# A change to a kernel

A Trainium2 kernel in Tile for eight cores. Each change is traced through the code before it is run; then its result is given, and at the end why.

## The inputs

From the reference program:

~~~python
kernel_name = 'mk_seq_preln_d1_jaxref_r4_d279df'
_drawn_inputs = setup_float32
def setup_float32(seed: int=0):
    np.random.seed(seed)
    _w = jnp.asarray
    def _L0_attn_setup():
        import jax, jax.numpy as jnp
        import numpy as np
        N_HEADS = 16
        def _rope_tables(C, d_head):
            i = jnp.arange(d_head // 2, dtype=jnp.float32)
            theta = jnp.power(10000.0, -2.0 * (i - 1.0) / d_head)
            ang = jnp.arange(C, dtype=jnp.float32)[:, None] * theta[None, :]
            return (jnp.cos(ang), jnp.sin(ang))
        def _rotate(t, cos, sin):
            te, to = (t[..., 0::2], t[..., 1::2])
            re = te * cos - to * sin
            ro = te * sin + to * cos
            return jnp.stack([re, ro], axis=-1).reshape(t.shape)
        key = jax.random.key(0)
        k1, k2, k3 = jax.random.split(key, 3)
        B, C, D = (2, 512, 256)
        x = jax.random.normal(k1, (B, C, D), dtype=jnp.float32)
        Wqkv = jax.random.normal(k2, (D, 3 * D), dtype=jnp.float32) * 0.02
        Wout = jax.random.normal(k3, (D, D), dtype=jnp.float32) * 0.02
        bout = jnp.zeros((D,), dtype=jnp.float32)
        return {'x': x, 'Wqkv': Wqkv, 'Wout': Wout, 'bout': bout}
    _L0_attn_in = _L0_attn_setup()
    def _L0_ffn_setup():
        import jax, jax.numpy as jnp
        import numpy as np
        D_MODEL = 256
        EXPERT_DIM = 128
        N_EXPERTS = 8
        TOP_K = 2
        def _sq_relu(h):
            return jnp.square(jax.nn.relu(h))
        key = jax.random.key(0)
        ks = jax.random.split(key, 6)
        s = 0.02
        x = jax.random.normal(ks[0], (2, 512, D_MODEL), dtype=jnp.float32)
        Ws1 = jax.random.normal(ks[1], (D_MODEL, EXPERT_DIM), dtype=jnp.float32) * s
        Ws2 = jax.random.normal(ks[2], (EXPERT_DIM, D_MODEL), dtype=jnp.float32) * s
        W1 = jax.random.normal(ks[3], (N_EXPERTS, D_MODEL, EXPERT_DIM), dtype=jnp.float32) * s
        W2 = jax.random.normal(ks[4], (N_EXPERTS, EXPERT_DIM, D_MODEL), dtype=jnp.float32) * s
        Wr = jax.random.normal(ks[5], (D_MODEL, N_EXPERTS), dtype=jnp.float32) * s
        return {'x': x, 'Ws1': Ws1, 'Ws2': Ws2, 'W1': W1, 'W2': W2, 'Wr': Wr}
    _L0_ffn_in = _L0_ffn_setup()
    _d = {'L0_attn_x': _L0_attn_in['x'], 'L0_attn_Wqkv': _L0_attn_in['Wqkv'], 'L0_attn_Wout': _L0_attn_in['Wout'], 'L0_attn_bout': _L0_attn_in['bout'], 'L0_ffn_Ws1': _L0_ffn_in['Ws1'], 'L0_ffn_Ws2': _L0_ffn_in['Ws2'], 'L0_ffn_W1': _L0_ffn_in['W1'], 'L0_ffn_W2': _L0_ffn_in['W2'], 'L0_ffn_Wr': _L0_ffn_in['Wr']}
    _x0 = _d['L0_attn_x']
    _d['L0_attn_x'] = jax.random.normal(jax.random.fold_in(jax.random.key(0), 1), (8, 1024, 256), dtype=_x0.dtype)
    del _x0
    return _d
def setup_float32(seed=0):
    import zlib
    import numpy as np
    out = dict(_drawn_inputs(seed))
    spreads = {'L0_attn_bout': (0.0, 0.1)}
    factors = {}
    for name, (base, spread) in spreads.items():
        noise = np.random.default_rng([zlib.crc32(name.encode()), seed]).standard_normal(out[name].shape)
        drawn = base * np.exp(spread * noise) if base else spread * noise
        out[name] = jnp.asarray(drawn.astype(out[name].dtype))
    for name, factor in factors.items():
        out[name] = (out[name] * factor).astype(out[name].dtype)
    return out
def setup_inputs():
    return {k: jnp.asarray(v).astype(jnp.bfloat16) for k, v in setup_float32(0).items()}
~~~

## The kernel

This version passes the check below.

~~~python
import ml_dtypes
import numpy as np
from concourse import mybir, bass
import concourse.tile as tile
AF = mybir.ActivationFunctionType
ALU = mybir.AluOpType
ET = mybir.EngineType
F32 = mybir.dt.float32
BF = mybir.dt.bfloat16
C, D, H, DH, E, F = 1024, 256, 16, 16, 8, 128
CORES = ("core_a", "core_b", "hbm")
CHUNKS = [(0, 2), (2, 2), (4, 2), (6, 1), (7, 1)]
STREAM = [(0, 0), (1, 0), (0, 1), (0, 2), (0, 3), (1, 1), (1, 2), (1, 3)] + [(c, g) for c in (2, 3, 4) for g in range(4)]
BIG = 1.0e30
EPS = 1e-5
def input_shard_spec():
    return {"L0_attn_x": (CORES, None, None)}
def _tables():
    i = np.arange(DH // 2, dtype=np.float32)
    theta = np.power(np.float32(10000.0), np.float32(-2.0) * (i - np.float32(1.0)) / np.float32(DH)).astype(np.float32)
    ang = (np.arange(C, dtype=np.float32)[:, None] * theta[None, :]).astype(np.float32)
    cos, sin = np.cos(ang.astype(np.float64)), np.sin(ang.astype(np.float64))
    cs = np.zeros((32, C), np.float32)
    for d in range(DH):
        cs[d] = cos[:, d // 2]
        cs[16 + d] = (-1.0 if d % 2 == 0 else 1.0) * sin[:, d // 2]
    cs = np.tile(cs, (4, 1))
    ident = np.eye(128, dtype=np.float32)
    perm = np.zeros((128, 128), np.float32)
    for b in range(4):
        for j in range(16):
            perm[32 * b + j, 32 * b + j] = 1.0
            perm[32 * b + (j ^ 1), 32 * b + 16 + j] = 1.0
    r = np.arange(128)
    dup = ((r[:, None] // 32 == r[None, :] // 32) & (r[:, None] % 16 == r[None, :] % 16)).astype(np.float32)
    sel = np.zeros((128, 8, 128), np.float32)
    for e in range(8):
        sel[e, e, :] = -BIG
    bf = ml_dtypes.bfloat16
    small = np.concatenate([ident, perm, dup], axis=1).astype(bf)
    return small, cs.astype(bf), sel.reshape(128, -1)[:8].astype(bf)
def _rounds(q0, nq):
    segs = [("d", kt, q0, nq) for kt in range(8)]
    segs += [("n", kt, max(q0, kt), q0 + nq - max(q0, kt)) for kt in range(q0 + nq)]
    rounds, cur, used = [], [], 0
    for s in segs:
        if used + s[3] > 4:
            rounds.append((cur, used * 128))
            cur, used = [], 0
        cur.append(s + (used * 128,))
        used += s[3]
    rounds.append((cur, used * 128))
    return rounds
def kernel(tc, ins, outs):
    nc = tc.nc
    out = outs[0]
    small_n, cs_n, sel_n = _tables()
    small_d = nc.inline_tensor(small_n)
    cs_d = nc.inline_tensor(cs_n)
    sel_d = nc.inline_tensor(sel_n)
    x_d = ins["L0_attn_x"]
    with (
        tc.tile_pool(name="const", bufs=1) as cp,
        tc.tile_pool(name="exps", bufs=24) as ep,
        tc.tile_pool(name="work", bufs=2) as wp,
        tc.tile_pool(name="sc", bufs=3, space=bass.MemoryType.PSUM) as scp,
        tc.tile_pool(name="yb", bufs=1, space=bass.MemoryType.PSUM) as ybp,
        tc.tile_pool(name="ms", bufs=1, space=bass.MemoryType.PSUM) as msp,
        tc.manual_schedule(engines={ET.PE, ET.Activation, ET.DVE, ET.Pool}),
    ):
        x_sb = cp.tile([128, 8, D], BF, name="x_sb")
        xv = x_d[0].rearrange("(t p) d -> p t d", p=128)
        wqkv = cp.tile([128, 2, 3 * D], BF, name="wqkv")
        wv = ins["L0_attn_Wqkv"][:, :].rearrange("(k p) n -> p k n", p=128)
        small = cp.tile([128, 384], BF, name="small")
        cs = cp.tile([128, C], BF, name="cs")
        nc.sync.dma_start(out=x_sb[:, 0:2, :], in_=xv[:, 0:2, :])
        nc.scalar.dma_start(out=wqkv[:], in_=wv)
        nc.gpsimd.dma_start(out=small[:], in_=small_d[:, :])
        for t in range(1, 4):
            nc.sync.dma_start(out=x_sb[:, 2 * t:2 * t + 2, :], in_=xv[:, 2 * t:2 * t + 2, :])
        nc.sync.dma_start(out=cs[:], in_=cs_d[:, :])
        ident, perm, dup = small[:, 0:128], small[:, 128:256], small[:, 256:384]
        eps = cp.tile([128, 8], F32, name="eps")
        nc.vector.memset(eps[:], EPS)
        mhalf = cp.tile([128, 8], F32, name="mhalf")
        nc.vector.memset(mhalf[:], -0.5)
        warm = cp.tile([128, 8], F32, name="warm")
        nc.scalar.activation(warm[:], eps[:], AF.Exp)
        ones = cp.tile([128, 128], BF, name="ones")
        nc.vector.memset(ones[:], 1.0)
        nc.gpsimd.tensor_tensor(warm[:, 0:1], eps[:, 0:1], mhalf[:, 0:1], op=ALU.pow)
        def rstd_of(mv, n):
            ve = wp.tile([128, 8], F32, name="ve")
            nc.vector.tensor_scalar(ve[:, :n], mv[:, :n, 1], EPS, None, op0=ALU.add)
            rs = wp.tile([128, 8], F32, name="rs", bufs=4)
            nc.gpsimd.tensor_tensor(rs[:, :n], ve[:, :n], mhalf[:, :n], op=ALU.pow)
            return rs
        def stats(src, n):
            st = wp.tile([128, 2, 6], F32, name="st")
            mv = wp.tile([128, 2, 2], F32, name="mv", bufs=4)
            for j in range(n):
                nc.vector.bn_stats(st[:, j, :], src[:, j, :])
                nc.vector.bn_aggr(mv[:, j, :], st[:, j, :])
            return mv, rstd_of(mv, n)
        def norm(src, n, mr=None, second=None):
            mv, rs = mr or stats(src, n)
            xn = wp.tile([128, 2, D], BF, name="xn", bufs=4)
            for j in range(n):
                (second if second is not None and j else nc.vector).tensor_scalar(xn[:, j, :], src[:, j, :], mv[:, j, 0:1], rs[:, j:j + 1], op0=ALU.subtract, op1=ALU.mult)
            return xn
        raw = cp.tile([128, 4, 2, C], BF, name="raw")
        qp = cp.tile([128, 4, C], BF, name="qp")
        kp = cp.tile([128, 4, C], BF, name="kp")
        kd = cp.tile([128, 4, C], BF, name="kd")
        v = cp.tile([128, 8, H, 32], BF, name="v")
        xnT = cp.tile([128, 2, C], BF, name="xnT")
        kraw, qraw = raw[:, :, 1, :], raw[:, :, 0, :]
        def misc():
            return msp.tile([128, 512], F32, name="mst", tag="ms")
        wqk = cp.tile([128, 2, 2, H, 32], BF, name="wqk")
        def prep_wqk():
            for s in range(2):
                for k in range(2):
                    src = wqkv[:, k, s * D + 64:(s + 1) * D].rearrange("p (h i two) -> p h i two", h=12, two=2)
                    dst = wqk[:, s, k, 4:].rearrange("p h (b i two) -> p h b i two", b=2, two=2)
                    nc.gpsimd.tensor_copy(dst[:, :, 0].rearrange("p h i two -> p h (i two)"), src.rearrange("p h i two -> p h (i two)"))
                    nc.gpsimd.tensor_copy(dst[:, :, 1, :, 0], src[:, :, :, 1])
                    nc.gpsimd.tensor_copy(dst[:, :, 1, :, 1], src[:, :, :, 0])
        def proj_mm(g, s, c0, n, ps):
            for k in range(2):
                for r in range(4):
                    h = 4 * g + r
                    w = wqkv[:, k, s * D + h * 16:s * D + h * 16 + 32] if g == 0 else wqk[:, s, k, h, :]
                    nc.tensor.matmul(ps[32 * r:32 * r + 32, :n], w, xnT[:, k, c0:c0 + n], start=k == 0, stop=k == 1)
        def proj(g, s, hf):
            sl = slice(hf * 512, (hf + 1) * 512)
            ps = misc()
            proj_mm(g, s, hf * 512, 512, ps)
            nc.vector.tensor_copy(raw[:, g, s, sl], ps[:])
            if g:
                nc.vector.tensor_tensor((qp, kp)[s][:, g, sl], raw[:, g, s, sl], cs[:, sl], op=ALU.mult)
        def permute(g, s, c0, n):
            sl = slice(c0, c0 + n)
            ps = misc()
            nc.tensor.matmul(ps[:, :n], perm, raw[:, g, s, sl], start=True, stop=True)
            nc.vector.tensor_tensor((qp, kp)[s][:, g, sl], ps[:, :n], cs[:, sl], op=ALU.mult)
        def kdup(g, c0, n):
            sl = slice(c0, c0 + n)
            ps = misc()
            nc.tensor.matmul(ps[:, :n], dup, kp[:, g, sl], start=True, stop=True)
            nc.vector.tensor_copy(kd[:, g, sl], ps[:, :n])
        def vproj(t2):
            ps = misc()
            for j in range(2):
                t = t2 * 2 + j
                for k in range(2):
                    nc.tensor.matmul(ps[:, j * 256:(j + 1) * 256], xnT[:, k, t * 128:(t + 1) * 128], wqkv[:, k, 2 * D:], start=k == 0, stop=k == 1)
            nc.vector.tensor_copy(v[:, t2 * 2:t2 * 2 + 2, :, 0:16], ps[:].rearrange("p (t h d) -> p t h d", t=2, h=H))
        mr, xns = {}, {}
        def qstats(t):
            mr[t] = stats(x_sb[:, 2 * t:2 * t + 2, :], 2)
        def qnorm(t):
            xns[t] = norm(x_sb[:, 2 * t:2 * t + 2, :], 2, mr[t], nc.gpsimd if t else None)
        def quarter(t):
            xn = xns[t]
            tp = misc()
            tp = tp[:].bitcast(BF).rearrange("p (k t) -> p k t", k=4)
            for j in range(2):
                for k in range(2):
                    nc.tensor.transpose(tp[:, k, j * 128:(j + 1) * 128], xn[:, j, k * 128:(k + 1) * 128], ident)
            (nc.vector.tensor_copy if t else nc.scalar.copy)(xnT[:, :, t * 256:(t + 1) * 256], tp[:, 0:2, :])
            sl = slice(t * 256, (t + 1) * 256)
            if t == 0:
                ps = scp.tile([128, 2, 512], F32, name="sct", tag="sc")
                proj_mm(0, 1, 0, 256, ps[:, 0, :])
                proj_mm(0, 0, 0, 256, ps[:, 1, :])
                nc.vector.tensor_copy(raw[:, 0, 1, sl], ps[:, 0, 0:256])
                nc.scalar.copy(raw[:, 0, 0, sl], ps[:, 1, 0:256])
            else:
                ps = ybp.tile([128, 512], F32, name="ybt", tag="yb") if t < 3 else misc()
                proj_mm(0, 1, t * 256, 256, ps[:, 256:512])
                if t == 1:
                    proj_mm(0, 0, t * 256, 256, ps[:, 0:256])
                    nc.vector.tensor_copy(raw[:, 0, :, sl], ps[:].rearrange("p (s t) -> p s t", s=2))
                else:
                    nc.vector.tensor_copy(raw[:, 0, 1, sl], ps[:, 256:512])
        qstats(0)
        qstats(1)
        qnorm(0)
        quarter(0)
        qnorm(1)
        qstats(2)
        wout = cp.tile([128, 4, D], BF, name="wout")
        bout = cp.tile([1, D], BF, name="bout")
        w1 = cp.tile([128, 9, 2, F], BF, name="w1")
        w2 = cp.tile([128, 9, D], BF, name="w2")
        wr = cp.tile([128, 2, E], BF, name="wr")
        sel = cp.tile([8, 8, F], BF, name="sel")
        def late_loads():
            for r in range(4):
                nc.sync.dma_start(out=wout[32 * r:32 * r + 16, :, :], in_=ins["L0_attn_Wout"][:, :].rearrange("(g q p) n -> q p g n", g=4, q=4)[r])
            nc.sync.dma_start(out=bout[:], in_=ins["L0_attn_bout"][:].rearrange("(a n) -> a n", a=1))
            nc.sync.dma_start(out=wr[:], in_=ins["L0_ffn_Wr"][:, :].rearrange("(k p) e -> p k e", p=128))
            nc.sync.dma_start(out=sel[:], in_=sel_d[:, :].rearrange("p (e f) -> p e f", e=8))
            nc.sync.dma_start(out=w1[:, 0], in_=ins["L0_ffn_Ws1"][:, :].rearrange("(k p) f -> p k f", p=128))
            for e in range(8):
                nc.sync.dma_start(out=w1[:, 1 + e], in_=ins["L0_ffn_W1"][e].rearrange("(k p) f -> p k f", p=128))
            nc.sync.dma_start(out=w2[:, 0], in_=ins["L0_ffn_Ws2"][:, :])
            nc.sync.dma_start(out=w2[:, 1:], in_=ins["L0_ffn_W2"][:, :, :].rearrange("e p d -> p e d"))
        def memsets():
            nc.gpsimd.memset(v[:, :, :, 16:32], 0.0)
            nc.gpsimd.memset(wout[:], 0.0)
            prep_wqk()
            late_loads()
        P = lambda *a: lambda: proj(*a)
        jobs = [
            [lambda: quarter(1), lambda: qnorm(2), lambda: qstats(3)],
            [lambda: quarter(2), lambda: qnorm(3), memsets],
            [lambda: quarter(3)],
            [lambda: permute(0, 1, 0, 512)],
            [lambda: permute(0, 0, 0, 512)],
            [lambda: kdup(0, 0, 512)],
            [lambda: vproj(0)],
            [lambda: vproj(1)],
            [P(1, 1, 0)],
            [P(1, 0, 0)],
            [P(1, 1, 1)],
            [lambda: kdup(1, 0, 512)],
        ]
        for g in (2, 3):
            jobs += [[P(g, 1, 0)], [P(g, 0, 0)], [P(g, 1, 1)], [lambda g=g: kdup(g, 0, 512)]]
        jobs += [[P(0, 0, 1)], [lambda: permute(0, 0, 512, 512)], [lambda: permute(0, 1, 512, 512)], [lambda: kdup(0, 512, 512)]]
        for g in range(1, 4):
            jobs += [[P(g, 0, 1)], [lambda g=g: kdup(g, 512, 512)]]
        jobs += [[lambda: vproj(2)], [lambda: vproj(3)]]
        yn = cp.tile([128, 4, C], BF, name="yn")
        def scores(g, rnd):
            segs, used = rnd
            sc = [scp.tile([128, 2, 512], F32, name="sct", tag="sc") for _ in range(2)]
            for kind, kt, qt, n, c0 in segs:
                for r in range(4):
                    if kind == "d":
                        ks, qs, p = kraw, qraw, slice(32 * r, 32 * r + 16)
                    else:
                        ks, qs, p = kd, qp, slice(32 * r, 32 * r + 32)
                    nc.tensor.matmul(sc[r // 2][:, r % 2, c0:c0 + n * 128], ks[p, g, kt * 128:(kt + 1) * 128], qs[p, g, qt * 128:(qt + n) * 128], start=True, stop=True)
            ets = []
            for i in range(2):
                et = ep.tile([128, 2, 512], BF, name="et", tag="et")
                nc.scalar.activation(et[:, :, :used], sc[i][:, :, :used], AF.Exp, scale=0.25)
                for kind, kt, qt, n, c0 in segs:
                    if kind == "n" and kt == qt:
                        a = et[:, :, c0:c0 + 128]
                        nc.gpsimd.affine_select(out=a, in_=a, pattern=[[0, 2], [1, 128]], compare_op=ALU.is_ge, fill=0.0, base=0, channel_multiplier=-1)
                ets.append(et)
            return ets
        seen = set()
        dq = []
        def accumulate(c, g, rnd, ets, yb, last):
            q0, nq = CHUNKS[c]
            segs, used = rnd
            for m, (kind, kt, qt, n, c0) in enumerate(segs):
                for r in range(4):
                    rhs = ets[r // 2][:, r % 2, c0:c0 + n * 128]
                    o0 = (qt - q0) * 128 + (nq * 128 if kind == "d" else 0)
                    lhs = ones[:, 0:32] if kind == "d" else v[:, kt, 4 * g + r, :]
                    st = (c, g, r) not in seen
                    seen.add((c, g, r))
                    nc.tensor.matmul(yb[32 * r:32 * r + 32, o0:o0 + n * 128], lhs, rhs, start=st, stop=last and m == len(segs) - 1, skip_group_check=True)
        def finish(c, g, yb):
            q0, nq = CHUNKS[c]
            n = nq * 128
            ys = wp.tile([128, 512], F32, name="ys")
            rec = wp.tile([128, 256], F32, name="rec")
            nc.vector.tensor_copy(ys[:, :2 * n], yb[:, :2 * n])
            def norm_part(j):
                a = slice(j * 128, (j + 1) * 128)
                nc.vector.reciprocal(rec[:, a], ys[:, n + j * 128:n + (j + 1) * 128])
                nc.vector.tensor_tensor(yn[:, g, (q0 + j) * 128:(q0 + j + 1) * 128], ys[:, a], rec[:, a], op=ALU.mult)
            dq.extend([lambda j=j: norm_part(j) for j in range(nq)])
        def post(c):
            q0, nq = CHUNKS[c]
            tail = c == len(CHUNKS) - 1
            S = {}
            n = nq * 128
            def j_wout():
                S["x1"] = wp.tile([128, 2, D], F32, name="x1")
                ps = misc()
                for j in range(nq):
                    o = ps[:, j * 256:(j + 1) * 256]
                    nc.tensor.matmul(o, ones[0:1, :], bout[:, :], start=True, stop=False)
                    for g in range(4):
                        nc.tensor.matmul(o, yn[:, g, (q0 + j) * 128:(q0 + j + 1) * 128], wout[:, g, :], start=False, stop=g == 3)
                nc.vector.tensor_tensor(S["x1"][:, :nq, :].rearrange("p t d -> p (t d)"), ps[:, :nq * 256], x_sb[:, q0:q0 + nq, :].rearrange("p t d -> p (t d)"), op=ALU.add)
                S["xn"] = norm(S["x1"], nq)
            def j_xT():
                S["xT"] = wp.tile([128, 2, 256], BF, name="xT")
                ps = misc()[:].bitcast(BF).rearrange("p (k t) -> p k t", k=4)
                for j in range(nq):
                    for k in range(2):
                        nc.tensor.transpose(ps[:, k, j * 128:(j + 1) * 128], S["xn"][:, j, k * 128:(k + 1) * 128], ident)
                nc.vector.tensor_copy(S["xT"][:, :, :n], ps[:, 0:2, :n])
            def j_route():
                ps = misc()
                for j in range(nq):
                    for k in range(2):
                        nc.tensor.matmul(ps[:, j * 8:(j + 1) * 8], S["xT"][:, k, j * 128:(j + 1) * 128], wr[:, k, :], start=k == 0, stop=k == 1)
                lg = wp.tile([128, 2, 8], F32, name="lg")
                nc.vector.tensor_copy(lg[:, :nq, :].rearrange("p a b -> p (a b)"), ps[:, :nq * 8])
                mx = wp.tile([128, 2, 8], F32, name="mx")
                dd = wp.tile([128, 2], F32, name="dd")
                ee = wp.tile([128, 2], F32, name="ee")
                np1 = wp.tile([128, 2], F32, name="np1")
                nm = wp.tile([128, 2, 8], BF, name="nm")
                for j in range(nq):
                    nc.vector.max(mx[:, j, :], lg[:, j, :])
                nc.vector.tensor_tensor(dd[:, :nq], mx[:, :nq, 1], mx[:, :nq, 0], op=ALU.subtract)
                nc.scalar.activation(ee[:, :nq], dd[:, :nq], AF.Exp)
                nc.vector.tensor_scalar(np1[:, :nq], ee[:, :nq], 1.0, 1.0, op0=ALU.add, op1=ALU.is_gt)
                for j in range(nq):
                    nc.vector.tensor_scalar(nm[:, j, :], lg[:, j, :], mx[:, j, 0:1], np1[:, j:j + 1], op0=ALU.is_lt, op1=ALU.max)
                S["nm"] = nm
            def j_mask():
                ps = misc()[:].bitcast(BF)
                for j in range(nq):
                    nc.tensor.transpose(ps[0:8, j * 128:(j + 1) * 128], S["nm"][:, j, :], ident)
                S["mT"] = wp.tile([8, 256], BF, name="mT")
                nc.vector.tensor_copy(S["mT"][:, :n], ps[0:8, :n])
            def j_up(e0):
                if e0 == 0:
                    S["h"] = wp.tile([128, 9, 256], BF, name="h")
                ps = misc()
                ne = min(2 // nq, 9 - e0)
                for i in range(ne):
                    e = e0 + i
                    o = ps[:, i * n:(i + 1) * n]
                    for k in range(2):
                        nc.tensor.matmul(o, w1[:, e, k, :], S["xT"][:, k, :n], start=k == 0, stop=(k == 1 and e == 0))
                    if e:
                        nc.tensor.matmul(o, sel[:, e - 1, :], S["mT"][:, :n], start=False, stop=True)
                r = wp.tile([128, 512], BF, name="r")
                nc.vector.tensor_scalar(r[:, :ne * n], ps[:, :ne * n], 0.0, None, op0=ALU.max)
                rv = r[:, :ne * n].rearrange("p (e t) -> p e t", e=ne)
                nc.gpsimd.tensor_tensor(S["h"][:, e0:e0 + ne, :n], rv, rv, op=ALU.mult)
            def j_down(j, part):
                if j == 0 and part == 0:
                    S["o"] = cp.tile([128, nq, D], BF, name=f"o{q0}")
                if part == 0:
                    S["dp"] = misc()
                ps = S["dp"]
                for e in ((0, 1, 2, 3, 4), (5, 6, 7, 8))[part]:
                    nc.tensor.matmul(ps[:, 0:256], S["h"][:, e, j * 128:(j + 1) * 128], w2[:, e, :], start=e == 0, stop=e == 8)
                if part == 1:
                    nc.vector.tensor_tensor(S["o"][:, j, :], ps[:, 0:256], S["x1"][:, j, :], op=ALU.add)
            def j_send():
                ev = cp.tile([128, 8, nq, D], BF, name=f"ev{q0}")
                with tc.collective(replica_groups=[list(range(8))], shared_outs=[ev[:]], sems=1) as cc:
                    (recv,) = cc.sems
                    inc = cc.remote_dma_broadcast_einops(ev[:].rearrange("p r t d -> p r (t d)"), S["o"][:].rearrange("p t d -> p (t d)"), remote_sem=recv, repeat="R p f -> S p R f")
                    cc.wait_inc(recv, inc, acquire=[ev[:]])
                ov = out.rearrange("r (t p) d -> p r t d", p=128)
                for j in range(nq):
                    if tail:
                        nc.sync.dma_start(out=ov[:, 0:4, q0 + j, :], in_=ev[:, 0:4, j, :])
                        nc.scalar.dma_start(out=ov[:, 4:8, q0 + j, :], in_=ev[:, 4:8, j, :])
                    else:
                        nc.sync.dma_start(out=ov[:, :, q0 + j, :], in_=ev[:, :, j, :])
            def j_tail_wout_a():
                S["x1"] = wp.tile([128, 2, D], F32, name="x1")
                S["ps"] = misc()
                nc.tensor.matmul(S["ps"][:, 0:256], ones[0:1, :], bout[:, :], start=True, stop=False)
                for g in range(3):
                    nc.tensor.matmul(S["ps"][:, 0:256], yn[:, g, q0 * 128:(q0 + 1) * 128], wout[:, g, :], start=False, stop=False)
            def j_tail():
                ps = S["ps"]
                nc.tensor.matmul(ps[:, 0:256], yn[:, 3, q0 * 128:(q0 + 1) * 128], wout[:, 3, :], start=False, stop=True)
                nc.vector.tensor_tensor(S["x1"][:, 0, :], ps[:, :256], x_sb[:, q0, :], op=ALU.add)
                S["xn"] = norm(S["x1"], 1)
                j_xT()
                hps = [scp.tile([128, 2, 512], F32, name="sct", tag="sc") for _ in range(3)]
                S["h"] = wp.tile([128, 9, 256], BF, name="h")
                lp = msp.tile([128, 512], F32, name="mst", tag="ms")
                xT = S["xT"]
                for k in range(2):
                    nc.tensor.matmul(lp[:, 0:8], xT[:, k, 0:128], wr[:, k, :], start=k == 0, stop=k == 1)
                mx = wp.tile([128, 2, 8], F32, name="mx")
                ee = wp.tile([128, 2], F32, name="ee")
                np1 = wp.tile([128, 2], F32, name="np1")
                nm = wp.tile([128, 2, 8], BF, name="nm")
                nc.vector.max(mx[:, 0, :], lp[:, 0:8])
                nc.scalar.activation(ee[:, 0:1], mx[:, 0, 0:1], AF.Exp, bias=mx[:, 0, 1:2], scale=-1.0)
                nc.vector.tensor_scalar(np1[:, 0:1], ee[:, 0:1], 1.0, 1.0, op0=ALU.add, op1=ALU.is_gt)
                nc.vector.tensor_scalar(nm[:, 0, :], lp[:, 0:8], mx[:, 0, 0:1], np1[:, 0:1], op0=ALU.is_lt, op1=ALU.max)
                for e in range(9):
                    o = hps[e // 4][:, 0, (e % 4) * 128:(e % 4 + 1) * 128]
                    for k in range(2):
                        nc.tensor.matmul(o, w1[:, e, k, :], xT[:, k, :128], start=k == 0 and e % 4 == 0, stop=False, skip_group_check=True)
                mpt = ybp.tile([128, 512], F32, name="ybt", tag="yb")
                mp = mpt[:].bitcast(BF)
                nc.tensor.transpose(mp[0:8, 0:128], nm[:, 0, :], ident)
                mT = wp.tile([8, 256], BF, name="mT")
                nc.vector.tensor_copy(mT[:, :128], mp[0:8, :128])
                for e in range(1, 9):
                    o = hps[e // 4][:, 0, (e % 4) * 128:(e % 4 + 1) * 128]
                    nc.tensor.matmul(o, sel[:, e - 1, :], mT[:, :128], start=False, stop=True, skip_group_check=True)
                h = S["h"]
                for b, eng in ((0, "a"), (1, "v"), (2, "a")):
                    ne = min(4, 9 - 4 * b)
                    r = wp.tile([128, 512], BF, name="r")
                    if eng == "a":
                        nc.scalar.activation(r[:, :ne * 128], hps[b][:, 0, :ne * 128], AF.Relu)
                    else:
                        nc.vector.tensor_scalar(r[:, :ne * 128], hps[b][:, 0, :ne * 128], 0.0, None, op0=ALU.max)
                    rv = r[:, :ne * 128].rearrange("p (e t) -> p e t", e=ne)
                    nc.vector.tensor_tensor(h[:, 4 * b:4 * b + ne, :128], rv, rv, op=ALU.mult)
                j_down(0, 0)
                j_down(0, 1)
                j_send()
            if tail:
                return j_tail_wout_a, j_tail
            js = [[j] for j in (j_wout, j_xT, j_route, j_mask)]
            js += [[lambda e=e: j_up(e)] for e in range(0, 9, 2 // nq)]
            js += [[lambda j=j, p=p: j_down(j, p)] for j in range(nq) for p in range(2)]
            js += [[j_send]]
            return js
        avseq = []
        for c, g in STREAM:
            rs = _rounds(*CHUNKS[c])
            for i, rnd in enumerate(rs):
                avseq.append((c, g, i, rnd, i == 0, i == len(rs) - 1))
        first = [a for a in avseq if a[1] == 0 and a[0] < 2]
        dens = [a for a in first if a[2] < 4]
        scseq = dens + [a for a in first if a not in dens] + [a for a in avseq if a not in first]
        ybs, done = {}, {}
        LAST = len(CHUNKS) - 1
        tail_jobs = post(LAST)
        def drain():
            c, g, i, rnd, fst, last = avseq.pop(0)
            if fst:
                ybs[c, g] = ybp.tile([128, 512], F32, name="ybt", tag="yb")
            accumulate(c, g, rnd, done[c, g, i][1], ybs[c, g], last)
            if last:
                finish(c, g, ybs[c, g])
                if c == LAST and g == 2:
                    dq.append(lambda: jobs.append([tail_jobs[0]]))
                elif g == 3 and c < LAST:
                    dq.append(lambda: jobs.extend(post(c)))
        def ready(n):
            return avseq and avseq[0][:3] in done and done[avseq[0][:3]][0] <= n - 2
        def left(n):
            return sum(1 for s in scseq[n:] if s[0] == scseq[n][0])
        for n, (c, g, i, rnd, fst, last) in enumerate(scseq):
            done[c, g, i] = (n, scores(g, rnd))
            todo = list(jobs.pop(0)) if jobs else []
            if c >= 2 and jobs and len(jobs) > left(n):
                todo += jobs.pop(0)
            for j in todo[:-1]:
                j()
            if ready(n):
                drain()
            for j in todo[-1:]:
                j()
            if ready(n - 1):
                drain()
            if dq:
                dq.pop(0)()
        while jobs or dq:
            if jobs:
                for j in jobs.pop(0):
                    j()
            if dq:
                dq.pop(0)()
        while avseq:
            drain()
            while dq:
                dq.pop(0)()
        while jobs:
            for j in jobs.pop(0):
                j()
        tail_jobs[1]()
~~~

## The check

Each version is built for the chip and then run in the instruction-level simulator with its race detector on. The run must end, and the outputs must be finite and agree with the reference within bounds. A version can fail by a data race, a semaphore race, a deadlock, NaN or inf, wrong values, a read of memory that it has not written, or a refusal by the build. The simulator fills memory that was never written with NaN and refuses most reads of bytes that still belong to an earlier tile. Tile gives a tile its slot at its first write; tiles of one tag take their slots in the order in which the code first writes them, while other ready work may be reordered; a deadlock over slots is found when the kernel is built.

## Change 1, to the kernel above

~~~diff
--- before.py
+++ after.py
@@ -61,7 +61,7 @@
     x_d = ins["L0_attn_x"]
     with (
         tc.tile_pool(name="const", bufs=1) as cp,
-        tc.tile_pool(name="exps", bufs=24) as ep,
+        tc.tile_pool(name="exps", bufs=20) as ep,
         tc.tile_pool(name="work", bufs=2) as wp,
         tc.tile_pool(name="sc", bufs=3, space=bass.MemoryType.PSUM) as scp,
         tc.tile_pool(name="yb", bufs=1, space=bass.MemoryType.PSUM) as ybp,
@@ -75,8 +75,8 @@
         small = cp.tile([128, 384], BF, name="small")
         cs = cp.tile([128, C], BF, name="cs")
         nc.sync.dma_start(out=x_sb[:, 0:2, :], in_=xv[:, 0:2, :])
+        nc.scalar.dma_start(out=small[:], in_=small_d[:, :])
         nc.scalar.dma_start(out=wqkv[:], in_=wv)
-        nc.gpsimd.dma_start(out=small[:], in_=small_d[:, :])
         for t in range(1, 4):
             nc.sync.dma_start(out=x_sb[:, 2 * t:2 * t + 2, :], in_=xv[:, 2 * t:2 * t + 2, :])
         nc.sync.dma_start(out=cs[:], in_=cs_d[:, :])
@@ -162,7 +162,7 @@
             mr[t] = stats(x_sb[:, 2 * t:2 * t + 2, :], 2)
         def qnorm(t):
             xns[t] = norm(x_sb[:, 2 * t:2 * t + 2, :], 2, mr[t], nc.gpsimd if t else None)
-        def quarter(t):
+        def qT(t):
             xn = xns[t]
             tp = misc()
             tp = tp[:].bitcast(BF).rearrange("p (k t) -> p k t", k=4)
@@ -170,6 +170,7 @@
                 for k in range(2):
                     nc.tensor.transpose(tp[:, k, j * 128:(j + 1) * 128], xn[:, j, k * 128:(k + 1) * 128], ident)
             (nc.vector.tensor_copy if t else nc.scalar.copy)(xnT[:, :, t * 256:(t + 1) * 256], tp[:, 0:2, :])
+        def qP(t):
             sl = slice(t * 256, (t + 1) * 256)
             if t == 0:
                 ps = scp.tile([128, 2, 512], F32, name="sct", tag="sc")
@@ -178,18 +179,19 @@
                 nc.vector.tensor_copy(raw[:, 0, 1, sl], ps[:, 0, 0:256])
                 nc.scalar.copy(raw[:, 0, 0, sl], ps[:, 1, 0:256])
             else:
-                ps = ybp.tile([128, 512], F32, name="ybt", tag="yb") if t < 3 else misc()
+                ps = ybp.tile([128, 512], F32, name="ybt", tag="yb")
                 proj_mm(0, 1, t * 256, 256, ps[:, 256:512])
+                nc.vector.tensor_copy(raw[:, 0, 1, sl], ps[:, 256:512])
                 if t == 1:
                     proj_mm(0, 0, t * 256, 256, ps[:, 0:256])
-                    nc.vector.tensor_copy(raw[:, 0, :, sl], ps[:].rearrange("p (s t) -> p s t", s=2))
-                else:
-                    nc.vector.tensor_copy(raw[:, 0, 1, sl], ps[:, 256:512])
+                    nc.vector.tensor_copy(raw[:, 0, 0, sl], ps[:, 0:256])
         qstats(0)
         qstats(1)
         qnorm(0)
-        quarter(0)
+        qT(0)
         qnorm(1)
+        qP(0)
+        qT(1)
         qstats(2)
         wout = cp.tile([128, 4, D], BF, name="wout")
         bout = cp.tile([1, D], BF, name="bout")
@@ -215,9 +217,9 @@
             late_loads()
         P = lambda *a: lambda: proj(*a)
         jobs = [
-            [lambda: quarter(1), lambda: qnorm(2), lambda: qstats(3)],
-            [lambda: quarter(2), lambda: qnorm(3), memsets],
-            [lambda: quarter(3)],
+            [lambda: qP(1), lambda: qnorm(2), lambda: qT(2), lambda: qstats(3)],
+            [lambda: qP(2), lambda: qnorm(3), lambda: qT(3), memsets],
+            [lambda: qP(3)],
             [lambda: permute(0, 1, 0, 512)],
             [lambda: permute(0, 0, 0, 512)],
             [lambda: kdup(0, 0, 512)],
@@ -268,11 +270,25 @@
                     st = (c, g, r) not in seen
                     seen.add((c, g, r))
                     nc.tensor.matmul(yb[32 * r:32 * r + 32, o0:o0 + n * 128], lhs, rhs, start=st, stop=last and m == len(segs) - 1, skip_group_check=True)
+        recs = {}
+        def early_rec(c, g, yb):
+            nq = CHUNKS[c][1]
+            n = nq * 128
+            recs[c, g] = wp.tile([128, 256], F32, name="rec")
+            def part(j):
+                nc.vector.reciprocal(recs[c, g][:, j * 128:(j + 1) * 128], yb[:, n + j * 128:n + (j + 1) * 128])
+            dq.extend([lambda j=j: part(j) for j in range(nq)])
         def finish(c, g, yb):
             q0, nq = CHUNKS[c]
             n = nq * 128
+            yo = yn[:, g, q0 * 128:q0 * 128 + n]
+            if c:
+                while dq:
+                    dq.pop(0)()
+                nc.vector.tensor_tensor(yo, yb[:, 0:n], recs[c, g][:, :n], op=ALU.mult)
+                return
             ys = wp.tile([128, 512], F32, name="ys")
-            rec = wp.tile([128, 256], F32, name="rec")
+            rec = wp.tile([128, 256], F32, name="rec0")
             nc.vector.tensor_copy(ys[:, :2 * n], yb[:, :2 * n])
             def norm_part(j):
                 a = slice(j * 128, (j + 1) * 128)
@@ -367,59 +383,82 @@
                     else:
                         nc.sync.dma_start(out=ov[:, :, q0 + j, :], in_=ev[:, :, j, :])
             def j_tail_wout_a():
-                S["x1"] = wp.tile([128, 2, D], F32, name="x1")
-                S["ps"] = misc()
-                nc.tensor.matmul(S["ps"][:, 0:256], ones[0:1, :], bout[:, :], start=True, stop=False)
+                S["ps"] = ps = misc()
+                nc.tensor.matmul(ps[:, 0:256], ident, x_sb[:, q0, :], start=True, stop=False)
+                nc.tensor.matmul(ps[:, 0:256], ones[0:1, :], bout[:, :], start=False, stop=False)
                 for g in range(3):
-                    nc.tensor.matmul(S["ps"][:, 0:256], yn[:, g, q0 * 128:(q0 + 1) * 128], wout[:, g, :], start=False, stop=False)
+                    nc.tensor.matmul(ps[:, 0:256], yn[:, g, q0 * 128:(q0 + 1) * 128], wout[:, g, :], start=False, stop=False)
             def j_tail():
-                ps = S["ps"]
-                nc.tensor.matmul(ps[:, 0:256], yn[:, 3, q0 * 128:(q0 + 1) * 128], wout[:, 3, :], start=False, stop=True)
-                nc.vector.tensor_tensor(S["x1"][:, 0, :], ps[:, :256], x_sb[:, q0, :], op=ALU.add)
-                S["xn"] = norm(S["x1"], 1)
-                j_xT()
+                x1 = S["ps"][:, 0:256]
+                nc.tensor.matmul(x1, yn[:, 3, q0 * 128:(q0 + 1) * 128], wout[:, 3, :], start=False, stop=True)
+                st = wp.tile([128, 2, 6], F32, name="st")
+                mv = wp.tile([128, 2, 2], F32, name="mv", bufs=4)
+                nc.vector.bn_stats(st[:, 0, :], x1)
+                nc.vector.bn_aggr(mv[:, 0, :], st[:, 0, :])
+                xc = wp.tile([128, 2, D], BF, name="xn", bufs=4)
+                nc.vector.tensor_scalar(xc[:, 0, :], x1, mv[:, 0, 0:1], None, op0=ALU.subtract)
+                rs = rstd_of(mv, 1)
                 hps = [scp.tile([128, 2, 512], F32, name="sct", tag="sc") for _ in range(3)]
-                S["h"] = wp.tile([128, 9, 256], BF, name="h")
-                lp = msp.tile([128, 512], F32, name="mst", tag="ms")
-                xT = S["xT"]
+                tp = hps[0][:, 1, :].bitcast(BF)
                 for k in range(2):
-                    nc.tensor.matmul(lp[:, 0:8], xT[:, k, 0:128], wr[:, k, :], start=k == 0, stop=k == 1)
+                    nc.tensor.transpose(tp[:, k * 128:(k + 1) * 128], xc[:, 0, k * 128:(k + 1) * 128], ident)
+                xT = wp.tile([128, 2, 256], BF, name="xT")
+                nc.vector.tensor_copy(xT[:, :, 0:128], tp[:, 0:256].rearrange("p (k t) -> p k t", k=2))
+                r2 = wp.tile([128, 2], F32, name="r2")
+                lp = hps[1][:, 1, 0:8]
+                for k in range(2):
+                    nc.tensor.matmul(lp, xT[:, k, 0:128], wr[:, k, :], start=k == 0, stop=k == 1)
                 mx = wp.tile([128, 2, 8], F32, name="mx")
+                dd = wp.tile([128, 2], F32, name="dd")
                 ee = wp.tile([128, 2], F32, name="ee")
                 np1 = wp.tile([128, 2], F32, name="np1")
                 nm = wp.tile([128, 2, 8], BF, name="nm")
-                nc.vector.max(mx[:, 0, :], lp[:, 0:8])
-                nc.scalar.activation(ee[:, 0:1], mx[:, 0, 0:1], AF.Exp, bias=mx[:, 0, 1:2], scale=-1.0)
+                nc.vector.max(mx[:, 0, :], lp)
+                nc.vector.tensor_scalar(dd[:, 0:1], mx[:, 0, 1:2], mx[:, 0, 0:1], rs[:, 0:1], op0=ALU.subtract, op1=ALU.mult)
+                nc.scalar.activation(ee[:, 0:1], dd[:, 0:1], AF.Exp)
                 nc.vector.tensor_scalar(np1[:, 0:1], ee[:, 0:1], 1.0, 1.0, op0=ALU.add, op1=ALU.is_gt)
-                nc.vector.tensor_scalar(nm[:, 0, :], lp[:, 0:8], mx[:, 0, 0:1], np1[:, 0:1], op0=ALU.is_lt, op1=ALU.max)
-                for e in range(9):
+                nc.vector.tensor_scalar(nm[:, 0, :], lp, mx[:, 0, 0:1], np1[:, 0:1], op0=ALU.is_lt, op1=ALU.max)
+                nc.vector.tensor_tensor(r2[:, 0:1], rs[:, 0:1], rs[:, 0:1], op=ALU.mult)
+                def up(e):
                     o = hps[e // 4][:, 0, (e % 4) * 128:(e % 4 + 1) * 128]
                     for k in range(2):
                         nc.tensor.matmul(o, w1[:, e, k, :], xT[:, k, :128], start=k == 0 and e % 4 == 0, stop=False, skip_group_check=True)
-                mpt = ybp.tile([128, 512], F32, name="ybt", tag="yb")
-                mp = mpt[:].bitcast(BF)
+                def mask(e):
+                    o = hps[e // 4][:, 0, (e % 4) * 128:(e % 4 + 1) * 128]
+                    nc.tensor.matmul(o, sel[:, e - 1, :], mT[:, :128], start=False, stop=True, skip_group_check=True)
+                h = wp.tile([128, 9, 256], BF, name="h")
+                for e in range(7):
+                    up(e)
+                mp = hps[2][:, 1, :].bitcast(BF)
                 nc.tensor.transpose(mp[0:8, 0:128], nm[:, 0, :], ident)
                 mT = wp.tile([8, 256], BF, name="mT")
                 nc.vector.tensor_copy(mT[:, :128], mp[0:8, :128])
-                for e in range(1, 9):
-                    o = hps[e // 4][:, 0, (e % 4) * 128:(e % 4 + 1) * 128]
-                    nc.tensor.matmul(o, sel[:, e - 1, :], mT[:, :128], start=False, stop=True, skip_group_check=True)
-                h = S["h"]
-                for b, eng in ((0, "a"), (1, "v"), (2, "a")):
-                    ne = min(4, 9 - 4 * b)
-                    r = wp.tile([128, 512], BF, name="r")
-                    if eng == "a":
-                        nc.scalar.activation(r[:, :ne * 128], hps[b][:, 0, :ne * 128], AF.Relu)
-                    else:
-                        nc.vector.tensor_scalar(r[:, :ne * 128], hps[b][:, 0, :ne * 128], 0.0, None, op0=ALU.max)
-                    rv = r[:, :ne * 128].rearrange("p (e t) -> p e t", e=ne)
-                    nc.vector.tensor_tensor(h[:, 4 * b:4 * b + ne, :128], rv, rv, op=ALU.mult)
-                j_down(0, 0)
-                j_down(0, 1)
+                up(7)
+                up(8)
+                for e in range(1, 4):
+                    mask(e)
+                for e in range(4, 9):
+                    mask(e)
+                r = wp.tile([128, 9 * 128], BF, name="r9")
+                rv = r[:].rearrange("p (e t) -> p e t", e=9)
+                nc.vector.tensor_scalar(r[:, 0:256], hps[0][:, 0, 0:256], 0.0, None, op0=ALU.max)
+                nc.scalar.activation(r[:, 256:512], hps[0][:, 0, 256:512], AF.Relu)
+                nc.vector.tensor_tensor(h[:, 0:2, :128], rv[:, 0:2], rv[:, 0:2], op=ALU.mult)
+                nc.scalar.activation(r[:, 512:1024], hps[1][:, 0, :], AF.Relu)
+                nc.vector.tensor_tensor(h[:, 2:4, :128], rv[:, 2:4], rv[:, 2:4], op=ALU.mult)
+                nc.vector.tensor_scalar(r[:, 1024:1152], hps[2][:, 0, 0:128], 0.0, None, op0=ALU.max)
+                nc.vector.tensor_tensor(h[:, 4:9, :128], rv[:, 4:9], rv[:, 4:9], op=ALU.mult)
+                dp = ybp.tile([128, 512], F32, name="ybt", tag="yb")
+                for e in range(9):
+                    nc.tensor.matmul(dp[:, 0:256], h[:, e, 0:128], w2[:, e, :], start=e == 0, stop=e == 8)
+                S["o"] = cp.tile([128, nq, D], BF, name=f"o{q0}")
+                x1s = wp.tile([128, 256], F32, name="x1s")
+                nc.scalar.copy(x1s[:], x1)
+                nc.vector.scalar_tensor_tensor(S["o"][:, 0, :], dp[:, 0:256], r2[:, 0:1], x1s[:], op0=ALU.mult, op1=ALU.add)
                 j_send()
             if tail:
                 return j_tail_wout_a, j_tail
-            js = [[j] for j in (j_wout, j_xT, j_route, j_mask)]
+            js = [[j_wout], [], [], [j_xT], [], [j_route], [], [], [j_mask]]
             js += [[lambda e=e: j_up(e)] for e in range(0, 9, 2 // nq)]
             js += [[lambda j=j, p=p: j_down(j, p)] for j in range(nq) for p in range(2)]
             js += [[j_send]]
@@ -440,6 +479,8 @@
             if fst:
                 ybs[c, g] = ybp.tile([128, 512], F32, name="ybt", tag="yb")
             accumulate(c, g, rnd, done[c, g, i][1], ybs[c, g], last)
+            if c and i == 2 * CHUNKS[c][1] - 1:
+                early_rec(c, g, ybs[c, g])
             if last:
                 finish(c, g, ybs[c, g])
                 if c == LAST and g == 2:
~~~

### Trace

1. Hunks in order.
   - `exps` goes from `bufs=24` to 20 (tag `et`).
   - The `small` load moves from the gpsimd queue to the scalar queue, ahead of `wqkv`.
   - `quarter` splits into `qT` (tag `ms`) and `qP`. `qP` takes `ybt` (tag `yb`, `bufs=1`) for every t above 0, where t = 3 took `misc()` before; its copies into `raw` split in two.
   - The start order becomes qT(0), qnorm(1), qP(0), qT(1); the first three job lists are rewritten.
   - `early_rec` is new: tag `rec`, reading the denominators out of `yb`. `finish` for c ≥ 1 multiplies straight from PSUM, and c = 0 uses `rec0`.
   - The tail keeps x1 in the `ms` bank, uses the second banks of `hps`, and uses one `yb` tile for the down product.
   - `js` gains empty lists; `drain` calls `early_rec`.

2. `et` slots. Each round takes two tiles, so 20 slots hold 10 rounds. `_rounds(0,2)` gives d rounds 0 to 3 and n round 4; `_rounds(2,2)` gives rounds 0 to 5. `scseq` therefore opens with (0,0,0..3) at n = 0..3, (1,0,0..3) at n = 4..7, and (0,0,4) at n = 8. `ready` asks `done[...][0] <= n - 2`, so (0,0,4) can drain at n = 10. By then four rounds are drained, and rounds n = 4 to 10 are live: 7 rounds, 14 tiles. Even strict rotation lets round 14 follow round 4, since (1,0,0) drains at n = 10 through `ready(n - 1)`. No shortage here.

3. `small` on the scalar queue. Its first reader is the transpose with `ident` in `qT(0)`, and the tile's dependency on the DMA is tracked whatever queue issues it. Closed.

4. `qT`/`qP` at the start. `qT(0)` writes `xnT` columns 0..255 before `qP(0)` reads them, and `qT(1)` needs `xns[1]`, which `qnorm(1)` sets two lines earlier. `qT(2)` follows `qnorm(2)`, and `qT(3)` follows `qnorm(3)`, whose `mr[3]` comes from `qstats(3)` in job 0. No key is missing.

5. `yb` slots in the first trips. Pool `yb` has one slot and PE is under `manual_schedule`, so its instructions keep code order. Does every `ybt` tile finish before the next is first written?
   - n = 0: scores(0,0,0), then qP(1), which writes and copies out its tile. `ready(0)` is false.
   - n = 1: scores(0,0,1), then qP(2): tile written and copied out. `ready(1)` needs 0 <= -1: false.
   - n = 2: scores(0,0,2), `todo = [qP(3)]`. `todo[:-1]` is empty, so `if ready(n)` comes first: `done[0,0,0][0]` is 0 and 0 <= 0 holds. `drain()` runs with `fst` true, so `ybs[0, 0] = ybp.tile(...)`, and `accumulate` writes it with `ones` and `et`. That tile now owns the only slot.
   - Still n = 2: `for j in todo[-1:]` runs qP(3), which makes another `ybt` and writes it with `proj_mm(0, 1, 768, 256, ps[:, 256:512])`.

6. Can the tile of (0,0) be released before that write? Its remaining accessors are the matmuls of rounds 1 to 4 and `nc.vector.tensor_copy(ys[:, :2 * n], yb[:, :2 * n])` in `finish(0, 0)`. Round 4 is scored at n = 8 and drained at n = 10. All those matmuls stand behind qP(3)'s matmuls in PE's order. So qP(3)'s first matmul waits for a slot, the slot waits for the DVE copy, and that copy waits for PE matmuls behind qP(3). It is a cycle independent of timing. The earlier text avoided it with `if t < 3 else misc()`, and that clause is removed.

7. Could something reorder it away? The first write of (0,0)'s tile precedes qP(3)'s in the code, and tiles of a tag take slots in that order. Scores of n = 3 also need it: segments `d` with kt = 6, 7 read `kraw` columns 768..1023, which only qP(3) writes, so even the data flow puts qP(3) ahead of round 3 of the same accumulation. The cycle stands.

8. `early_rec`. It fires at `i == 2 * nq - 1`: for nq = 2, i = 3, the last d round; for nq = 1, i = 1, after 8 segments at 4 a round. The denominator columns are then complete, later n segments write other columns, and `finish` empties `dq` before using `recs`. The Trainium skill's PSUM page says engines must not be on one bank × quadrant together; Tile orders the DVE read against PE in the tile, so no collision arises.

9. `finish` reading PSUM: `yb` is its only PSUM input and `recs` is in SBUF, so VectorE's limit of one PSUM tensor input holds. The final `scalar_tensor_tensor` takes `dp` from PSUM and `x1s` from SBUF: also legal.

10. Tail numerics. The tail centres x1 but does not scale it; logits, and so their order, scale by a positive rstd. `dd` multiplies by `rs`, giving the gap used by the exp. Relu squared scales by rstd², which is `r2`. The mask term of -1e30 still drives relu to zero. The algebra holds.

11. Tail banks. `ms` holds x1 from `j_tail_wout_a` to the end, and the new `j_tail` calls no `misc()`. The transposes and `lp` sit in `hps[0..2][:, 1]`, second banks apart from the expert sums, so a `start` there clears no expert bits. PSUM stays 6 + 1 + 1 = 8 banks. The empty lists in `js` pass through `todo[:-1]` harmlessly.

12. Weighing: everything else traced closes. The single `yb` slot is held by the open accumulation of (0,0) while qP(3), ahead of the rest of that accumulation on PE, needs the same slot. This occurs on every schedule and should surface when slots are resolved at build, as a deadlock.

Verdict before the run: it deadlocks (chance of passing: 3 in 100).

### Result

The version deadlocked.

~~~text
concourse.bass_interp.DeadlockException: Deadlock detected!
Tile ybt_358 (needed by I-359, InstMatmult from kernel.py::135) is waiting for a slot of tag 'yb' of pool 'yb' (bufs=1); all of that tag's slots are held by ybt_349.
If the tiles on a line above must be live at the same time, raise bufs= for their tag or give some of them another tag.
Core 0, ins I-360, InstMatmult from kernel.py::135 deadlocked waiting for instruction I-359, InstMatmult from kernel.py::135 to start in instruction I-360
Core 0, ins I-361, InstMatmult from kernel.py::135 deadlocked waiting for instruction I-359, InstMatmult from kernel.py::135 to start in instruction I-361
Core 0, ins I-363, InstMatmult from kernel.py::135 deadlocked waiting for instruction I-360, InstMatmult from kernels/tile_own_9
~~~

## Trying a fix

Steps 5 to 7 found it. `ybt_349` is the tile `drain()` opens for (0,0) at n = 2, and `ybt_358`, first written by I-359 at `kernel.py::135`, is that of `qP(3)`. The gap of nine fits the eight matmuls of round 0. Only t = 3 needs the `misc()` bank back.

~~~diff
--- before.py
+++ after.py
@@ -180,5 +180,5 @@
                 nc.scalar.copy(raw[:, 0, 0, sl], ps[:, 1, 0:256])
             else:
-                ps = ybp.tile([128, 512], F32, name="ybt", tag="yb")
+                ps = ybp.tile([128, 512], F32, name="ybt", tag="yb") if t < 3 else misc()
                 proj_mm(0, 1, t * 256, 256, ps[:, 256:512])
                 nc.vector.tensor_copy(raw[:, 0, 1, sl], ps[:, 256:512])
~~~

`qP(3)` now takes the `ms` slot, whose last user, `qT(3)`, ends with a copy to `xnT` issued one trip earlier. The next `misc()`, in `permute(0, 1, 0, 512)`, follows the copy to `raw`. PSUM stays at 6 + 1 + 1 banks. What remains is a fault the deadlock hid: the reciprocals read from an open accumulation, or the unscaled tail. Both trace as sound, so a pass is likely. Chance of passing: 86 in 100.

The patched version passed the check.

The run confirms that the deadlock over `yb` is gone and that no fault the check can see lay behind it; the patched version was not run on a chip. It cures the fault for the check: `qP(3)` takes the one slot of tag `ms` again. It gives up the change's move of that one projection to `yb`, which must now queue with the other `misc()` tiles. The rest of the change stays, with no hunk tested alone.

## Why change 1 failed

The deciding rule is the slot rule stated under the check: a tile takes its slot at its first write, and tiles of one tag are first written in code order. With `bufs=1`, the accumulator of chunk 0, head group 0 therefore comes first. Before the change, `if t < 3 else misc()` kept `quarter(3)`, run at the same point of the loop, out of tag `yb`.

On a chip. The build stops while the instructions are being ordered, so no program exists and nothing reaches a chip.

The trace in hindsight. The forecast was right. Steps 5 and 6 decided it, and step 7 adds the data cycle through `kraw`, so the result does not rest on code order on PE alone. The recount agrees: `_rounds(0,2)` gives five rounds and `_rounds(2,2)` six, round 4 of (0,0) is scored at n = 8 and drained at n = 10, and PSUM holds 6 + 1 + 1 banks. The patched version's pass shows that the points of steps 2 and 8 to 11 raise no failure in the simulator. The trace named no second fault, and the run showed none.

To carry over. When a change moves a tile to another tag, list in code order every first write under that tag, and check that an earlier tile whose slot a later one needs can reach its last access without waiting, through data or through an engine's order, for the later tile's instructions.
